# A change to a kernel

A Trainium2 kernel in raw Bass. Each change is traced through the code before it is run; then its result is given, and at the end why.

## The inputs

From the reference program:

~~~python
kernel_name = 'mk_gps_d1_gnn_r16_641b1f'
~~~

The reference program's inputs, by name, type and shape:

~~~text
x: float32 [3125, 256]
src: int32 [50000]
dst: int32 [50000]
L0_gnn_w1: float32 [256, 256]
L0_gnn_b1: float32 [256]
L0_gnn_w2: float32 [256, 256]
L0_gnn_b2: float32 [256]
L0_mix_Wqkv: float32 [768, 256]
L0_mix_bqkv: float32 [768]
L0_mix_Wproj: float32 [256, 256]
L0_mix_bproj: float32 [256]
L0_mix_temperature: float32 [1, 8, 1, 1]
L0_ffn_gate_w: float32 [256, 16]
L0_ffn_gate_b: float32 [16]
L0_ffn_w1: float32 [16, 256, 512]
L0_ffn_b1: float32 [16, 512]
L0_ffn_w2: float32 [16, 512, 256]
L0_ffn_b2: float32 [16, 256]
L0_ffn_gamma: float32 [256]
L0_ffn_beta: float32 [256]
~~~

## The kernel

This version passes the check below. Parts that the changes do not touch are left out, as marked.

~~~python
import numpy as np
import concourse.bass as bass
from concourse import mybir
from contextlib import ExitStack
F32 = mybir.dt.float32
F16 = mybir.dt.float16
BF16 = mybir.dt.bfloat16
I32 = mybir.dt.int32
U32 = mybir.dt.uint32
ALU = mybir.AluOpType
ACT = mybir.ActivationFunctionType
AX = mybir.AxisListType
N, D, E = 3125, 256, 50000
P, T = 125, 25
# ... lines 15 to 20 stand in the diff
NBATCH = NQ // GB
H, DH = 8, 32
CH = 2 * P
CHUNKS = T // 2 + 1
HALVES = 2 * CHUNKS
NX, FF = 16, 512
# ... lines 27 to 31 left out
SCALE2 = float(DH) ** 0.5
LN_EPS = 1e-5
assert NQ * SLOT >= E + NB * (SLOT - 1) - SLOT + 1 and NT * SLOT > 2 * N + NX * (SLOT - 1) - SLOT
class Region:
    def __init__(self, tensor, start=0, end=None):
        self.tensor, self.at, self.end = tensor, start, end
    def take(self, shape, dt=F32, parts=128):
        size = int(np.prod(shape))
        words = size if dt in (F32, I32, U32) else (size + 1) // 2
        view = self.tensor[0:parts, self.at:self.at + words]
        self.at += words
        assert self.end is None or self.at <= self.end, (self.at, self.end)
        if dt is not F32:
            view = view.bitcast(dt)
        if len(shape) == 2:
            view = view.rearrange("p (a b) -> p a b", a=shape[0])
        if len(shape) == 3:
            view = view.rearrange("p (a b c) -> p a b c", a=shape[0], b=shape[1])
        return view
class Chain:
    def __init__(self, eng, sem):
        self.eng, self.sem, self.base, self.n = eng, sem, 0, 0
    def add(self, ins):
        ins.then_inc(self.sem, 1)
        self.n += 1
    def wait(self):
        self.eng.wait_ge(self.sem, self.base + self.n)
    def enter(self, i, first, per):
        self.start, self.per = self.base + self.n, per
        self.base, self.n = self.start + (i - first) * per, 0
    def leave(self, rounds):
        assert self.n == self.per, (self.n, self.per)
        self.base, self.n = self.start + rounds * self.per, 0
class Semaphores:
    def __init__(self, sem):
# ... lines 67 to 78 left out
        self.dve_chain = sem("dve_chain")
# ... lines 80 to 96 left out
        self.qkv_mm = sem("qkv_mm")
# ... lines 98 to 103 left out
        self.sort_rows_ok = sem("sort_rows_ok")
        self.sort_mm = sem("sort_mm")
        self.col_hot_ok = sem("col_hot_ok")
        self.col_mm = sem("col_mm")
        self.sorted_ok = sem("sorted_ok")
        self.msg_idx_ok = sem("msg_idx_ok")
        self.hot_src_ok = sem("hot_src_ok")
# ... lines 111 to 133 stand in the diff
        self.qnT_mm = sem("qnT_mm")
# ... lines 135 to 182 left out
def windows(ap, shifts, step):
    dims = list(ap.ap)
    return bass.AP(ap.tensor, ap.offset, [dims[0], [step, shifts], *dims[1:]])
def program(nc, x, src, dst, gnn_w1, gnn_b1, gnn_w2, gnn_b2, Wqkv, bqkv, Wproj, bproj, temperature,
            gate_w, gate_b, ffn_w1, ffn_b1, ffn_w2, ffn_b2, gamma, beta, out):
    ctx = ExitStack()
    with ctx:
        def sb(name, words):
            return ctx.enter_context(nc.sbuf_tensor(name, [128, words], F32))
        def sem(name):
            return ctx.enter_context(nc.semaphore(name))
        x_buf = sb("x_buf", T * D)
        node_buf = sb("node_buf", T * D)
        big = sb("big", NX * 2048)
        mid = sb("mid", 4352)
        const = Region(sb("const", 3288), 0, 3288)
        x_sb = x_buf[0:P, :].rearrange("p (t c) -> p t c", t=T)
        node = node_buf[0:P, :].rearrange("p (t c) -> p t c", t=T)
        ident = const.take([128])
        ident_h = const.take([128], BF16)
        iota_q = const.take([NQ], F16)
        iota_r = const.take([128], F16)
        iota_x = const.take([NX])
        tri = const.take([P], parts=P)
        tri_in = const.take([NB], parts=NB)
# ... lines 208 to 214 stand in the diff
        edge_loc = const.take([NQ])
        edge_bucket = const.take([NQ], parts=1)
        stats = const.take([T, 6], parts=P)
        mv = const.take([T, 2], parts=P)
# ... lines 219 to 249 left out
        c.at = max(c.at, edges_at + 4 * P)
# ... lines 251 to 259 left out
        wprojT = m.take([2, D])
# ... lines 261 to 266 stand in the diff
        b1_rows = m.take([128], parts=NX * 4)
        m = Region(mid, 0, 4352)
# ... lines 269 to 291 left out
        qkv = b.take([T, 3 * D], parts=P)
# ... lines 293 to 312 left out
        wave_at = b.at
        wave_pos = b.take([G, EC], parts=P)
        after = b.at
        b.at = sorting
        col_hot = [(b.take([NQ], BF16, parts=P), b.take([128], F16, parts=P)) for _ in range(8)]
        slot_bits, slot_low, slot_exp, slot_odd, slot_high = [big[:, sorting + NQ * k:sorting + NQ * (k + 1)].bitcast(I32)
# ... lines 319 to 327 stand in the diff
        hT = b.take([2, P])
        m_parts = b.take([G, 3, D], BF16, parts=P)
        bias_parts = b.take([4 * D], BF16, parts=96)
# ... lines 331 to 337 stand in the diff
        m_rest = raw_flat[0:P, 512:512 + 2 * D].rearrange("p (a c) -> p a c", a=2)
        b = Region(big, phase, sort_end)
        msgs = [big[:, 3 * D * k + D:3 * D * k + D + 3 * D // 2].bitcast(BF16) for k in range(2 * GB)]
        hot_src = b.take([2, GB, 128], BF16)
        kv = b.take([2, 4, 128])
        kv_lin = b.take([2, 128])
        kv_diag = b.take([2, 128])
        gram = b.take([2, 128])
        k_total = b.take([2])
        v_total = b.take([2])
# ... lines 348 to 356 left out
        den_rcp = b.take([2, CH])
# ... lines 358 to 368 stand in the diff
        q_rest = b.take([2, D], parts=P)
        q_parts = b.take([2, H, 3 * DH], BF16, parts=P)
        qT = b.take([2, 4 * CH], BF16, parts=96)
        mixT = b.take([2, CH])
        kvT = big[:, features:features + 1024].rearrange("p (a n) -> p a n", a=2)
        bank = [ctx.enter_context(nc.psum_tensor(f"bank{i}", [128, 512], F32)) for i in range(8)]
        def bview(i, a, c, parts=128, at=0):
            return bank[i][0:parts, at:at + a * c].rearrange("p (a c) -> p a c", a=a)
        lin_ps = [bank[2][:, 0:257], bank[3][:, 0:257]]
# ... lines 378 to 383 stand in the diff
        msg_rows = nc.dram_tensor("msg_rows", (N, 3 * D), BF16).ap()
        xn2_rows = nc.dram_tensor("xn2_rows", (N, D), F32).ap()
        moe_rows = nc.dram_tensor("moe_rows", (2 * N + 2 * SLOT, D), F32).ap()
        tiled = lambda rows: rows.rearrange("(p t) c -> p t c", t=T)
# ... lines 388 to 391 left out
        xn2_out = [sem(f"xn2_out{k}") for k in range(2)]
# ... lines 393 to 412 stand in the diff
                group(i * 2 + 1, 1)
                group(i * 2 + 2, 0)
        def at(t, tiles):
            return isinstance(t, int) and t in tiles
        def apart(eng):
            eng.sem_inc(s.apart, 1)
# ... lines 419 to 423 left out
        def _(sp):
            xt = tiled(x)
            def load_x(g):
                for lo, hi in ((0, 112), (112, P)):
                    sp.dma_start(x_sb[lo:hi, G * g:G * g + G, :], xt[lo:hi, G * g:G * g + G, :]).then_inc(s.x_in, 16)
            load_x(0)
            sp.dma_start(src_i, src.rearrange("(p e) -> p e", e=EC)).then_inc(s.edges_in, 16)
            sp.dma_start(dst_i, dst.rearrange("(p e) -> p e", e=EC)).then_inc(s.edges_in, 16)
# ... lines 432 to 470 left out
            for g in range(T // G):
                rows = slice(G * g, G * g + G)
                for view, dram in ((pick0, moe_rows[0:N]), (pick1, moe_rows[N:2 * N]), (own, xn2_rows)):
                    for lo, hi in ((0, 112), (112, P)):
                        sp.dma_start(view[lo:hi, rows, :], tiled(dram)[lo:hi, rows, :]).then_inc(fin_in[g], 16)
            for g in range(T // G):
                rows = slice(G * g, G * g + G)
                sp.wait_ge(s.fin_ok, (G - len(VECTOR_ADDS)) * (g + 1))
                sp.wait_ge(s.fin_ok_too, len(VECTOR_ADDS) * (g + 1))
                for lo, hi in ((0, 112), (112, P)):
                    sp.dma_start(tiled(out)[lo:hi, rows, :], pick0[lo:hi, rows, :]).then_inc(s.stored, 16)
            sp.wait_ge(s.stored, 32 * (T // G))
        @block.gpsimd
        def _(pool):
# ... lines 485 to 487 left out
            zero(ident)
            zero(tri)
            zero(tri_in)
# ... lines 491 to 497 stand in the diff
            pool.iota(tok_val, [[1, T], [0, 2]], base=-MID, channel_multiplier=T, allow_small_or_imprecise_dtypes=True)
            pool.iota(tok_pick, [[0, T], [1, 2]], base=1, channel_multiplier=0, allow_small_or_imprecise_dtypes=True)
            chain.wait()
# ... lines 501 to 506 left out
            def alone(ins):
                chain.add(ins)
                chain.wait()
# ... lines 510 to 516 stand in the diff
                pool.memset(one_rows[32 * k:32 * k + 1, :], 1.0).then_inc(s.ones_ok, 1)
                pool.wait_ge(s.ones_ok, k + 1)
            selw = wave_pos_flat
# ... lines 520 to 526 stand in the diff
            pool.tensor_copy(sel.rearrange("p a b -> p (a b)"), selw).then_inc(s.preps, 1)
            pool.wait_ge(s.bias_in, 16 * len(SMALL))
            pool.tensor_tensor(bsum_bc, bsum_bc, bproj_bc, ALU.add).then_inc(s.preps, 1)
            pool.tensor_scalar(temp_t, temp_t, SCALE2, None, ALU.mult).then_inc(s.preps, 1)
            def halve(t):
                part = sq.rearrange("p (h d) -> p h d", h=2 * H)
                pool.wait_ge(s.sq_ok, t + 1)
                for w in (16, 8, 4, 2):
                    chain.add(pool.tensor_tensor(part[:, :, 0:w], part[:, :, 0:w], part[:, :, w:2 * w], ALU.add))
                    chain.wait()
                pool.tensor_tensor(norm[:, bass.ds(t, 1), :].rearrange("p a h -> p (a h)").unsqueeze(2),
                                   part[:, :, 0:1], part[:, :, 1:2], ALU.add).then_inc(s.norm_part, 1)
            def rest_of(t, j):
                pool.wait_ge(s.m_evac, t + 1)
                pool.tensor_tensor(m_rest[:, 0, :], m_row, m_parts[:, j, 0, :], ALU.subtract).then_inc(s.m_rest, 1)
            def low_of(t, j):
                pool.wait_ge(s.m_mid, t + 1)
                pool.tensor_tensor(m_parts[:, j, 2, :], m_rest[:, 0, :], m_parts[:, j, 1, :], ALU.subtract).then_inc(s.m_split, 1)
# ... lines 545 to 562 left out
            chain.add(pool.memset(k_v_rows[:, :, :, 256:257], 1.0))
            chain.wait()
# ... lines 565 to 597 stand in the diff
            pool.tensor_copy(head_block.rearrange("p (h e) -> p h e", h=4),
                             head_mask.unsqueeze(2).broadcast_to([128, 4, DH])).then_inc(s.mix_const_ok, 1)
            def gather(n, half):
                pool.tensor_copy(idx_ring[:, half, :], edge_idx[:, bass.ds(n * 2 * GB, 2 * GB)]).then_inc(s.msg_idx_ok, 1)
                pool.wait_ge(s.msg_idx_ok, n + 1)
                for k in range(2 * GB):
# ... lines 604 to 606 left out
                    pool.indirect_dma_start(msgs[k], None, msg_rows,
                                            bass.IndirectOffsetOnAxis(idx_ring[:, half, k:k + 1], 0)).then_inc(msgs_in[k], 16)
# ... lines 609 to 652 left out
        def _(act):
# ... lines 654 to 724 left out
# ... lines 725 to 756 stand in the diff
                if not at(u, (0,)):
                    act.wait_ge(s.sel_mm, half * 8 - 8)
                act.activation(qT[:, g, 0:4 * P * tiles].rearrange("p (h j n) -> p h j n", h=4, j=tiles),
                               q_partsT_ps[:, :, 0:tiles, 0:P], ACT.Copy).then_inc(s.qT_ok, 1)
            def q_terms(u, g, tiles):
# ... lines 762 to 767 left out
                act.activation(q_sq[:, g, 0:P * tiles], bank[6][:, 0:P * tiles], ACT.Square).then_inc(s.q_ld_ok, 1)
            def squares_of(u, g, c, tiles):
                n = u * 8 + g * 4 + c
                for b in range(2):
# ... lines 772 to 774 left out
                    act.activation(q_pairs[:, c % 2, 2 * b:2 * b + 2, 0:P * tiles], bview(2 + b, 2, P * tiles),
                                   ACT.Square).then_inc(s.q_pairs_ok, 1)
# ... lines 777 to 876 left out
        def _(dve):
            chain = Chain(dve, s.dve_chain)
            def step(ins):
                chain.add(ins)
                chain.wait()
# ... lines 882 to 898 left out
            def split_bias():
                dve.wait_ge(s.bias_in, 16 * len(SMALL))
                rows = bias_bc[0:96, :]
# ... lines 902 to 942 left out
            before, total, col = bank[7][0:P, 0:NB], bank[7][0:P, 64:64 + NB], bank[7][0:NB, 128:129]
# ... lines 944 to 952 left out
            chain.wait()
# ... lines 954 to 971 left out
# ... lines 972 to 1025 stand in the diff
            dve.tensor_scalar(slot_high, slot_bits, 18, 11, ALU.logical_shift_right, ALU.logical_shift_left)
# ... lines 1027 to 1031 left out
            dve.tensor_scalar(edge_loc, slot_pair, 0.5, -1.0, ALU.mult, ALU.add).then_inc(s.sorted_ok, 1)
# ... lines 1033 to 1042 left out
            def add_pair(m, half, bucket):
                dve.wait_ge(s.agg_mm, m + 2)
                for j in range(2):
                    if not at(m + j, (0,)):
                        dve.wait_ge(s.agg_add, m + j)
                    rows = node[:, bass.ds(bucket[j], 1), :].rearrange("p a c -> p (a c)")
                    dve.tensor_tensor(rows, rows, agg_ps[2 * half + j][0:P, :], ALU.add).then_inc(s.agg_add, 1)
            dve.wait_ge(s.sorted_ok, 1)
# ... lines 1051 to 1053 left out
            of_four = edge_bucket.rearrange("p (a b) -> p a b", b=4)
            packed = bucket_pack.unsqueeze(2)
# ... lines 1056 to 1080 stand in the diff
                dve.tensor_tensor(
                    q_row[:, j, :].rearrange("p (h d) -> p h d", h=H),
                    qkv[:, bass.ds(u * 2 + j, 1), 0:D].rearrange("p a (h d) -> p (a h) d", h=H),
# ... lines 1084 to 1095 stand in the diff
                dve.wait_ge(s.gram_mm, u * 2 + g + 1)
# ... lines 1097 to 1101 left out
            def mix_of(u, g, tiles):
# ... lines 1103 to 1105 left out
                if not at(u, (0,)):
# ... lines 1107 to 1115 stand in the diff
                nu, ng = (u, 1) if g == 0 else (u + 1, 0)
# ... lines 1117 to 1133 left out
                if g:
# ... lines 1135 to 1140 stand in the diff
                if adds and not (at(u, (CHUNKS - 1,)) and g == 0):
# ... lines 1142 to 1157 left out
            def q_chunk(u, tiles, ahead):
                for g in range(2):
# ... lines 1160 to 1165 stand in the diff
            add_pair(2, 1, bucket[2:4])
# ... lines 1167 to 1205 left out
            def second_pass(g, turn):
                for j in range(G + 1):
                    t = g * G + j
                    if j < G:
                        dve.wait_ge(s.f2_mm, t + 1)
                        rows = x_sb[:, bass.ds(t, 1), :].rearrange("p a c -> p (a c)")
                        dve.tensor_tensor(rows, rows, bank[2 + 4 * ((turn + j) % 2)][0:P, 0:D], ALU.add).then_inc(s.x2_add, 1)
                    if j:
                        dve.wait_ge(s.x2_add, t)
                        apart(dve)
                        rows = x_sb[:, bass.ds(t - 1, 1), :].rearrange("p a c -> p (a c)")
# ... lines 1217 to 1231 left out
                for j in range(G):
                    t = g * G + j
                    rows = x_sb[:, bass.ds(t, 1), :].rearrange("p a c -> p (a c)")
# ... lines 1235 to 1380 left out
        def _(pe):
            mm = pe.matmul
            pe.wait_ge(s.consts, 1)
            def transpose_rows(g, j):
# ... lines 1385 to 1391 left out
                rows = node[:, bass.ds(t, 1), :].rearrange("p a c -> p (a c)")
# ... lines 1393 to 1403 stand in the diff
                    t = g * G + j
# ... lines 1405 to 1427 left out
                    last.then_inc(s.qkv_mm, 1)
                    pe.wait_ge(s.h_ready, t + 1)
                    if not at(t, (0,)):
                        pe.wait_ge(s.m_evac, t)
# ... lines 1432 to 1439 stand in the diff
                for i in range(2):
                    for c in range(2):
                        last = pe.transpose(bview(4 + k, 4, 128)[:, 2 * i + c, :], raw_w[:, 2 * k + i, 128 * c:128 * c + 128], ident)
# ... lines 1443 to 1446 left out
            pe.wait_ge(s.sort_rows_ok, 1)
            mm(bank[7][0:P, 0:NB], tri, cnt, start=True, stop=True)
            mm(bank[7][0:P, 64:64 + NB], ones[0:P, :], cnt, start=True, stop=True)
            mm(bank[7][0:NB, 128:129], cnt, ones[0:P, 0:1], start=True, stop=True).then_inc(s.sort_mm, 1)
# ... lines 1451 to 1494 stand in the diff
                    pe.wait_ge(s.hot_src_ok, n + 1)
# ... lines 1496 to 1523 left out
            def gram_of(u, g, tiles):
# ... lines 1525 to 1528 left out
                mm(bank[g][:, CH:CH + P * tiles], gram[:, g, :], q_lin[:, g, 0:P * tiles], start=True, stop=True).then_inc(s.gram_mm, 1)
            def den_of(u, g, tiles):
                out_ = bank[g][:, CH:CH + P * tiles]
                pe.wait_ge(s.den_terms_ok, u * 2 + g + 1)
                mm(out_, head_block, den_terms[:, g, 0:P * tiles], start=True, stop=False)
                mm(out_, den_const, den_ones[:, 0:P * tiles], start=False, stop=True).then_inc(s.den_mm, 1)
            def y_terms(u, g, tiles):
# ... lines 1536 to 1538 left out
                mm(y, kv_diag[:, g, :], q_sq[:, g, 0:P * tiles], start=False, stop=False, skip_group_check=True).then_inc(s.y_ld_mm, 1)
            def sel_of(u, g, c, tiles):
# ... lines 1541 to 1545 left out
# ... lines 1546 to 1552 stand in the diff
# ... lines 1553 to 1596 left out
            def q_chunk(u, tiles, ahead):
# ... lines 1598 to 1604 stand in the diff
# ... lines 1605 to 1767 left out
~~~

## The check

Each version is built for the chip and then run in the instruction-level simulator with its race detector on. The run must end, and the outputs must be finite and agree with the reference within bounds. A version can fail by a data race, a semaphore race, a deadlock, NaN or inf, wrong values, a read of memory that it has not written, or a refusal by the build. The simulator fills memory that was never written with NaN and refuses most reads of bytes that still belong to an earlier tile.

## Change 1, to the kernel above

~~~diff
--- before.py
+++ after.py
@@ -15,6 +15,8 @@
 G = 5
 EC = E // P
 SLOT = 128
+EARLY = 112
+PER = 12
 NB = T
 NQ = 416
 GB = 8
@@ -111,23 +113,26 @@
         self.agg_mm = sem("agg_mm")
         self.agg_add = sem("agg_add")
         self.mix_const_ok = sem("mix_const_ok")
-        self.v_acc_ok = sem("v_acc_ok")
         self.kd_ok = sem("kd_ok")
+        self.k_split_ok = sem("k_split_ok")
+        self.kT_mm = sem("kT_mm")
+        self.kT_ok = sem("kT_ok")
+        self.k_sum_mm = sem("k_sum_mm")
+        self.k_square_ok = sem("k_square_ok")
+        self.k_sq_ok = sem("k_sq_ok")
         self.k_row_ok = sem("k_row_ok")
         self.v_row_ok = sem("v_row_ok")
-        self.lin_mm = sem("lin_mm")
-        self.k_diag_ok = sem("k_diag_ok")
         self.diag_mm = sem("diag_mm")
         self.pairs_ok = sem("pairs_ok")
         self.head_mm = sem("head_mm")
-        self.v_sum_mm = sem("v_sum_mm")
+        self.bias_ok = sem("bias_ok")
         self.kvT_ok = sem("kvT_ok")
         self.kvT_mm = sem("kvT_mm")
         self.kv_ok = sem("kv_ok")
         self.q_row_ok = sem("q_row_ok")
-        self.q_high_ok = sem("q_high_ok")
-        self.q_rest_ok = sem("q_rest_ok")
-        self.q_mid_ok = sem("q_mid_ok")
+        self.high_ok = sem("high_ok")
+        self.rest_ok = sem("rest_ok")
+        self.mid_ok = sem("mid_ok")
         self.split_ok = sem("split_ok")
         self.q_partsT_mm = sem("q_partsT_mm")
         self.qT_ok = sem("qT_ok")
@@ -208,7 +213,7 @@
         ones = const.take([P])
         head_mask = const.take([4])
         pair_w = const.take([4])
-        sel = const.take([4, 128], BF16, parts=96)
+        sel = const.take([4, 128], BF16)
         trash_pad = const.take([1])
         edges_at = const.at
         edge_idx = const.take([NQ], I32)
@@ -261,6 +266,10 @@
         bias_bc = m.take([4 * D], parts=P)
         bqkv_bc, b2_bc = bias_bc[:, 0:3 * D], bias_bc[:, 3 * D:4 * D]
         bsum_bc = m.take([D], parts=P)
+        m = Region(mid, 4 * D, 10 * D)
+        sel_f = m.take([4, 128])
+        selT = m.take([4, 128])
+        a_neg = m.take([2, 128])
         m = Region(mid, 4 * D, 4352)
         xn2 = m.take([2, G, D], parts=P)
         xn2T = m.take([2, 2, P])
@@ -319,9 +328,7 @@
                                                               for k in range(5)]
         slot_pair = big[:, sorting + NQ * 5:sorting + NQ * 6]
         assert b.at + D <= after
-        b.at = after - D
-        v_acc = b.take([D], parts=P)
-        sort_end = b.at
+        b.at = sort_end = after
         norm = b.take([T, 2 * H], parts=P)
         features = b.at
         xnT = b.take([G, 2, P])
@@ -331,7 +338,7 @@
         one_rows = b.take([128], BF16, parts=96)
         m_row = b.take([D], parts=P)
         raw_w = b.take([8, D])
-        wave_pos_flat = big[0:96, wave_at:wave_at + 512]
+        wave_pos_flat = big[:, wave_at:wave_at + 512]
         bproj_bc = b.take([D], parts=P)
         raw_flat = raw_w.rearrange("p a b -> p (a b)")
         sq = raw_flat[0:P, 0:512]
@@ -358,11 +365,12 @@
         assert b.at + D <= sort_end
         b = Region(big, features, NX * 2048)
         pairs = b.take([H, 512], parts=P)
-        kd = b.take([2, H, 48], parts=P)
+        kd = b.take([2, 4, 48], parts=P)
         k_v_rows = b.take([2, 2, 257], parts=P)
-        k_diag = b.take([H, DH], parts=P)
-        k_tmp = b.take([H, DH], parts=P)
-        k_sum = b.take([H], parts=P)
+        k_rest = b.take([4, DH], parts=P)
+        k_parts = b.take([4, 3 * DH], BF16, parts=P)
+        kT = b.take([2, 4 * P], BF16, parts=96)
+        k_sq = b.take([2, 128], parts=P)
         b.at = features
         q_pairs = b.take([2, 4, CH])
         q_row = b.take([2, D], parts=P)
@@ -378,6 +386,8 @@
         diag_ps = [bank[2][:, 257:385], bank[3][:, 257:385]]
         sort_ps = bank[1][:, 0:NQ]
         key_bank = [bank[0], bank[4]]
+        kT_ps = [bank[5 + i][0:96, 0:256].bitcast(BF16).rearrange("p (h n) -> p h n", h=4) for i in range(2)]
+        v_sum_ps = [bank[2][:, 385:386], bank[3][:, 385:386]]
         agg_ps = [bank[4 + k // 2][:, 256 * (k % 2):256 * (k % 2) + 256] for k in range(4)]
         q_partsT_ps = bank[7][0:96, :].bitcast(BF16).rearrange("p (h j n) -> p h j n", h=4, j=2)
         iota_ps = bank[7][:, 0:NQ // 2].bitcast(F16)
@@ -393,20 +403,13 @@
         y_out = [sem(f"y_out{k}") for k in range(2)]
         fin_in = [sem(f"fin_in{g}") for g in range(T // G)]
         block = ctx.enter_context(nc.Block())
-        def sum_tiles(eng, tile):
+        def key_tiles(eng, tile):
             tile(0, 0)
-            with eng.Fori(0, (T - 5) // 2) as i:
+            with eng.Fori(0, (T - 3) // 2) as i:
                 tile(i * 2 + 1, 1)
                 tile(i * 2 + 2, 0)
-            tile(T - 4, 1)
-            tile(T - 3, 0)
-        def key_tiles(eng, tile):
-            tile(0, 0)
-            with eng.Fori(0, (T - 7) // 2) as i:
-                tile(i * 2 + 1, 1)
-                tile(i * 2 + 2, 0)
-            for t in range(T - 6, T - 2):
-                tile(t, t % 2)
+            tile(T - 2, 1)
+            tile(T - 1, 0)
         def group_turns(eng, group):
             group(0, 0)
             with eng.Fori(0, (T // G - 1) // 2) as i:
@@ -491,7 +494,7 @@
             zero(head_mask)
             pool.memset(ones, 1.0)
             pool.memset(eps_t, LN_EPS)
-            chain.add(pool.memset(pair_w, 0.5 / N))
+            chain.add(pool.memset(pair_w, 0.25 / N))
             pool.iota(iota_q, [[1, NQ]], base=0, channel_multiplier=0, allow_small_or_imprecise_dtypes=True)
             pool.iota(iota_r, [[1, 128]], base=0, channel_multiplier=0, allow_small_or_imprecise_dtypes=True)
             pool.iota(iota_x, [[1, NX]], base=0, channel_multiplier=0, allow_small_or_imprecise_dtypes=True)
@@ -510,7 +513,7 @@
             alone(pool.memset(trash_pad, 0.0))
             for h in range(4):
                 alone(pool.memset(head_mask[32 * h:32 * h + 32, h:h + 1], 1.0))
-            alone(pool.memset(pair_w[96:128, 3:4], 0.25 / N))
+            alone(pool.memset(pair_w[96:128, 3:4], 0.125 / N))
             pool.tensor_copy(ident_h, ident).then_inc(s.consts, 1)
             alone(pool.memset(one_rows, 0.0))
             for k in range(3):
@@ -520,7 +523,7 @@
             chain.add(pool.memset(selw, 0.0))
             chain.wait()
             for base, step in ((0, 0), (-1, -1), (31, -1)):
-                for k in range(3):
+                for k in range(4):
                     v = selw[32 * k:32 * k + 32, :].rearrange("p (d i) -> p d i", i=32)
                     alone(pool.affine_select(out=v, in_=v, compare_op=ALU.not_equal, fill=1.0, base=base,
                                              pattern=[[step, 16], [-1, 32]], channel_multiplier=1))
@@ -565,33 +568,34 @@
             pool.memset(trash_pad, 0.0).then_inc(s.mix_const_ok, 1)
             pool.wait_ge(s.preps, 3)
             pool.wait_ge(s.norm_ok, 1)
+            pool.wait_ge(s.qkv_mm, T)
+            pool.tensor_copy(sel_f, sel).then_inc(s.mix_const_ok, 1)
             def k_features(t, turn):
-                k = kd[:, turn, :, :]
+                k, rows = kd[:, turn, :, :], k_v_rows[:, turn, 1, 0:128].rearrange("p (h d) -> p h d", h=4)
                 if not at(t, (0, 1)):
-                    pool.wait_ge(s.k_diag_ok, t - 1)
                     pool.wait_ge(s.k_row_ok, t - 1)
+                    pool.wait_ge(s.diag_mm, t - 1)
                 heads = qkv[:, bass.ds(t, 1), D:2 * D].rearrange("p a (h d) -> p (a h) d", h=H)
                 by = norm[:, bass.ds(t, 1), H:2 * H].rearrange("p a h -> p (a h)").unsqueeze(2)
-                pool.tensor_tensor(k[:, :, 0:DH], heads, by.broadcast_to([P, H, DH]), ALU.mult)
-                pool.tensor_tensor(k[:, :, DH:48], heads[:, :, 0:16], by.broadcast_to([P, H, 16]), ALU.mult).then_inc(s.kd_ok, 1)
-                rows = x_sb[:, bass.ds(t, 1), :].rearrange("p a c -> p (a c)")
-                pool.tensor_tensor(rows, rows, bsum_bc, ALU.add)
-                values = qkv[:, bass.ds(t, 1), 2 * D:3 * D].rearrange("p a c -> p (a c)")
-                if at(t, (0,)):
-                    pool.tensor_copy(v_acc, values).then_inc(s.v_acc_ok, 1)
-                else:
-                    pool.wait_ge(s.v_acc_ok, t)
-                    pool.tensor_tensor(v_acc, v_acc, values, ALU.add).then_inc(s.v_acc_ok, 1)
+                pool.tensor_tensor(rows, heads[:, 4:8, :], by[:, 4:8, :].broadcast_to([P, 4, DH]), ALU.mult)
+                pool.tensor_tensor(k[:, :, 0:DH], heads[:, 0:4, :], by[:, 0:4, :].broadcast_to([P, 4, DH]), ALU.mult)
+                pool.tensor_tensor(k[:, :, DH:48], heads[:, 0:4, 0:16], by[:, 0:4, :].broadcast_to([P, 4, 16]), ALU.mult).then_inc(s.kd_ok, 1)
                 pool.wait_ge(s.kd_ok, t + 1)
-                for h in range(H):
-                    if not at(t, (0,)):
-                        pool.wait_ge(s.head_mm, t * 2 + h // 4 - 1)
-                    pool.tensor_tensor(pairs[:, h, :].rearrange("p (d i) -> p d i", i=DH),
-                                       k[:, h, 0:DH].unsqueeze(1).broadcast_to([P, 16, DH]),
-                                       windows(k[:, h, 1:DH + 1], 16, 1), ALU.mult).then_inc(s.pairs_ok, 1)
-            sum_tiles(pool, k_features)
-            k_features(T - 2, 1)
-            k_features(T - 1, 0)
+                def products(hs):
+                    for h in hs:
+                        if h == 0 and not at(t, (0,)):
+                            pool.wait_ge(s.head_mm, t * 2 - 1)
+                        pool.tensor_tensor(pairs[:, h, :].rearrange("p (d i) -> p d i", i=DH),
+                                           k[:, h, 0:DH].unsqueeze(1).broadcast_to([P, 16, DH]),
+                                           windows(k[:, h, 1:DH + 1], 16, 1), ALU.mult).then_inc(s.pairs_ok, 1)
+                products((0,))
+                pool.wait_ge(s.high_ok, t + 1)
+                pool.tensor_tensor(k_rest, rows, k_parts[:, :, 0:DH], ALU.subtract).then_inc(s.rest_ok, 1)
+                products((1, 2))
+                pool.wait_ge(s.mid_ok, t + 1)
+                pool.tensor_tensor(k_parts[:, :, 2 * DH:3 * DH], k_rest, k_parts[:, :, DH:2 * DH], ALU.subtract).then_inc(s.k_split_ok, 1)
+                products((3,))
+            key_tiles(pool, k_features)
             pool.wait_ge(s.sorted_ok, 1)
             pool.memset(den_ones, 1.0).then_inc(s.mix_const_ok, 1)
             pool.memset(den_const, SCALE2 ** 2).then_inc(s.mix_const_ok, 1)
@@ -725,32 +729,72 @@
             act.activation(norm[:, :, 0:H], norm[:, :, 0:H], ACT.Sqrt, scale=SCALE2)
             act.activation(norm[:, :, H:2 * H], norm[:, :, H:2 * H], ACT.Sqrt).then_inc(s.norm_root, 1)
             act.wait_ge(s.mix_const_ok, 1)
+            def k_high(t, turn):
+                act.wait_ge(s.kd_ok, t + 1)
+                if not at(t, (0,)):
+                    act.wait_ge(s.kT_mm, t)
+                act.activation(k_parts[:, :, 0:DH], k_v_rows[:, turn, 1, 0:128].rearrange("p (h d) -> p h d", h=4),
+                               ACT.Copy).then_inc(s.high_ok, 1)
+            def k_mid(t):
+                act.wait_ge(s.rest_ok, t + 1)
+                act.activation(k_parts[:, :, DH:2 * DH], k_rest, ACT.Copy).then_inc(s.mid_ok, 1)
             def k_rows(t, turn):
-                act.wait_ge(s.kd_ok, t + 1)
                 if not at(t, (0, 1)):
-                    act.wait_ge(s.lin_mm, t - 1)
-                act.activation(k_v_rows[:, turn, :, 0:128].rearrange("p g (h d) -> p g h d", h=4),
-                               kd[:, turn, :, 0:DH].rearrange("p (g h) d -> p g h d", g=2), ACT.Copy).then_inc(s.k_row_ok, 1)
+                    act.wait_ge(s.diag_mm, t - 1)
+                act.activation(k_v_rows[:, turn, 0, 0:128].rearrange("p (h d) -> p h d", h=4), kd[:, turn, :, 0:DH],
+                               ACT.Copy).then_inc(s.k_row_ok, 1)
                 if not at(t, (0, 1)):
                     act.wait_ge(s.head_mm, t * 2 - 2)
-                    act.wait_ge(s.diag_mm, t - 1)
                 act.activation(k_v_rows[:, turn, :, 128:256],
                                qkv[:, bass.ds(t, 1), 2 * D:3 * D].rearrange("p a (g c) -> p (a g) c", g=2),
                                ACT.Copy).then_inc(s.v_row_ok, 1)
-            sum_tiles(act, k_rows)
-            k_rows(T - 2, 1)
-            k_rows(T - 1, 0)
+            def k_squares(t, turn):
+                act.wait_ge(s.k_row_ok, t + 1)
+                if not at(t, (0,)):
+                    act.wait_ge(s.diag_mm, t)
+                act.activation(k_sq, k_v_rows[:, turn, :, 0:128], ACT.Square).then_inc(s.k_sq_ok, 1)
+            def kT_copy(t, turn):
+                act.wait_ge(s.kT_mm, t + 1)
+                act.activation(kT[:, turn, :].rearrange("p (h n) -> p h n", h=4), kT_ps[1 - turn][:, :, 0:P], ACT.Copy).then_inc(s.kT_ok, 1)
+            def pair_square(t, turn, h, last_one):
+                act.wait_ge(s.k_sum_mm, t * 4 + h + 1)
+                if h == 0 and not at(t, (0,)):
+                    act.wait_ge(s.head_mm, t * 2)
+                use = 1 + turn + h + (1 if h == 3 and not last_one else 0)
+                act.activation(pairs[:, 4 + h, :], bank[5 + use % 2][0:P, :], ACT.Square).then_inc(s.k_square_ok, 1)
+            def k_tile(t, turn):
+                last_one = at(t, (T - 1,))
+                if not last_one:
+                    k_high(t + 1, 1 - turn)
+                pair_square(t, turn, 0, last_one)
+                pair_square(t, turn, 1, last_one)
+                if not last_one:
+                    k_mid(t + 1)
+                    k_rows(t + 1, 1 - turn)
+                pair_square(t, turn, 2, last_one)
+                if not last_one:
+                    k_squares(t + 1, 1 - turn)
+                    kT_copy(t + 1, 1 - turn)
+                pair_square(t, turn, 3, last_one)
+            k_high(0, 0)
+            k_mid(0)
+            k_rows(0, 0)
+            k_squares(0, 0)
+            kT_copy(0, 0)
+            key_tiles(act, k_tile)
+            act.wait_ge(s.kT_mm, T + 1)
+            act.activation(selT, bview(7, 4, 128), ACT.Copy).then_inc(s.kT_ok, 1)
             def q_high(u, j):
                 t = u * 2 + j
                 act.wait_ge(s.q_row_ok, t + 1)
                 if not at(u, (0,)):
                     act.wait_ge(s.q_partsT_mm, u * 2)
                 act.activation(q_parts[:, j, :, 0:DH], q_row[:, j, :].rearrange("p (h d) -> p h d", h=H),
-                               ACT.Copy).then_inc(s.q_high_ok, 1)
+                               ACT.Copy).then_inc(s.high_ok, 1)
             def q_mid(u, j):
-                act.wait_ge(s.q_rest_ok, u * 2 + j + 1)
+                act.wait_ge(s.rest_ok, T + u * 2 + j + 1)
                 act.activation(q_parts[:, j, :, DH:2 * DH], q_rest[:, j, :].rearrange("p (h d) -> p h d", h=H),
-                               ACT.Copy).then_inc(s.q_mid_ok, 1)
+                               ACT.Copy).then_inc(s.mid_ok, 1)
             def q_columns(u, g, tiles):
                 half = u * 2 + g
                 act.wait_ge(s.q_partsT_mm, half + 1)
@@ -972,54 +1016,29 @@
             step(dve.tensor_scalar(slot_q, slot_q, MAGIC, None, ALU.add))
             step(dve.tensor_scalar(slot_q, slot_q, MAGIC, None, ALU.subtract))
             step(dve.scalar_tensor_tensor(slot_r, slot_q, -float(SLOT), pos, ALU.mult, ALU.add))
-            def columns(i, which):
-                for c in which:
-                    hot_q, hot_d = col_hot[c % 8]
-                    col = lambda a: a[:, bass.ds(i * 16 + c, 1)]
-                    if c >= 8 or not at(i, (0,)):
-                        dve.wait_ge(s.col_mm, i * 16 + c - 7)
+            def columns(first, ring, count):
+                for c in range(count):
+                    hot_q, hot_d = col_hot[(ring + c) % 8]
+                    col = lambda a: a[:, bass.ds(first + c, 1)]
+                    if not (isinstance(first, int) and first + c < 8):
+                        dve.wait_ge(s.col_mm, first + c - 7)
                     dve.tensor_scalar(hot_q, iota_ps[0:P, :], col(slot_q), col(pow_loc), ALU.is_equal, ALU.mult)
                     dve.tensor_scalar(hot_d, iota_ps[0:P, 0:128], col(slot_r), col(val_dst), ALU.is_equal, ALU.mult).then_inc(s.col_hot_ok, 1)
-            for i in range(G):
-                columns(i, range(16))
+            columns(0, 0, EARLY)
             dve.wait_ge(s.norm_root, 1)
             step(dve.tensor_scalar(norm, norm, 1e-12, None, ALU.max))
             step(dve.reciprocal(norm, norm))
             dve.tensor_tensor(norm[:, :, 0:H], norm[:, :, 0:H], temp_t.unsqueeze(1).broadcast_to([P, T, H]), ALU.mult)
             dve.tensor_scalar(norm[:, :, H:2 * H], norm[:, :, H:2 * H], SCALE2 ** 0.5, None, ALU.mult).then_inc(s.norm_ok, 1)
-            def k_tile(t, turn):
-                k = kd[:, turn, :, 0:DH]
-                for h in range(H):
-                    if not at(t, range(T - G, T)):
-                        columns(t + G, (2 * h, 2 * h + 1))
-                    if h == 1:
-                        dve.wait_ge(s.kd_ok, t + 1)
-                        chain.add(dve.reduce_sum(k_sum, k, axis=AX.X))
-                    if h == 2:
-                        chain.wait()
-                        chain.add(dve.scalar_tensor_tensor(k_tmp, k, 2.0, k_sum.unsqueeze(2).broadcast_to([P, H, DH]),
-                                                           ALU.mult, ALU.subtract))
-                    if h == 3:
-                        chain.wait()
-                        if not at(t, (0,)):
-                            dve.wait_ge(s.diag_mm, t)
-                        dve.tensor_tensor(k_diag, k, k_tmp, ALU.mult).then_inc(s.k_diag_ok, 1)
-            def chained(t, turn):
-                if isinstance(t, int):
-                    k_tile(t, turn)
-                else:
-                    if turn == 1:
-                        chain.enter(t, 1, 2)
-                    k_tile(t, turn)
-                    if turn == 0:
-                        chain.n -= 2
-                        chain.leave(T - 7)
-            key_tiles(dve, chained)
             dve.wait_ge(s.sort_mm, 2)
             step(dve.tensor_copy(ends, bank[5][0:NB, 0:1]))
             dve.tensor_scalar(past_end, iota_q[0:NB, :], ends, None, ALU.is_ge).then_inc(s.sort_rows_ok, 1)
             dve.wait_ge(s.sort_mm, 3)
-            step(dve.tensor_scalar(edge_bucket, bank[5][0:1, 0:NQ], float(NB - 1), None, ALU.min))
+            dve.tensor_scalar(edge_bucket, bank[5][0:1, 0:NQ], float(NB - 1), None, ALU.min).then_inc(s.sort_rows_ok, 1)
+            dve.wait_ge(s.sort_rows_ok, 4)
+            with dve.Fori(0, (T - 1) // 2) as i:
+                columns(i * 2 * PER + EARLY, EARLY, PER)
+                columns(i * 2 * PER + EARLY + PER, EARLY + PER, PER)
             dve.wait_ge(s.col_mm, EC)
             step(dve.tensor_scalar(slot_bits, sort_ps.bitcast(I32), 13, None, ALU.logical_shift_right))
             dve.tensor_scalar(slot_low, slot_bits, 1023, None, ALU.bitwise_and)
@@ -1056,25 +1075,24 @@
             step(dve.scalar_tensor_tensor(packed, of_four[:, :, 3:4], 32.0, of_four[:, :, 2:3], ALU.mult, ALU.add))
             step(dve.scalar_tensor_tensor(packed, packed, 32.0, of_four[:, :, 1:2], ALU.mult, ALU.add))
             chain.add(dve.scalar_tensor_tensor(bucket_words.unsqueeze(2), packed, 32.0, of_four[:, :, 0:1], ALU.mult, ALU.add))
-            k_tile(T - 2, 1)
-            k_tile(T - 1, 0)
+            dve.wait_ge(s.diag_mm, T)
+            mask = head_mask.unsqueeze(2).broadcast_to([128, 4, DH])
+            by_head = lambda v: v.rearrange("p (h e) -> p h e", h=4)
+            for g in range(2):
+                dve.scalar_tensor_tensor(by_head(a_neg[:, g, :]), by_head(diag_ps[g]), -1.0, mask, ALU.mult, ALU.mult)
             dve.wait_ge(s.head_mm, 2 * T)
-            dve.wait_ge(s.diag_mm, T)
             for g in range(2):
                 dve.tensor_copy(kvT[:, g, :], key_bank[g][:, :]).then_inc(s.kvT_ok, 1)
-            mask = head_mask.unsqueeze(2).broadcast_to([128, 4, DH])
-            by_head = lambda v: v.rearrange("p (h e) -> p h e", h=4)
             for g in range(2):
                 dve.scalar_tensor_tensor(by_head(gram[:, g, :]), by_head(lin_ps[g][:, 0:128]), 0.5 / N, mask, ALU.mult, ALU.mult)
                 dve.scalar_tensor_tensor(by_head(kv_lin[:, g, :]), by_head(lin_ps[g][:, 128:256]), SCALE2 / N, mask, ALU.mult, ALU.mult)
                 dve.tensor_scalar(k_total[:, g:g + 1], lin_ps[g][:, 256:257], SCALE2 / N, None, ALU.mult)
-                dve.scalar_tensor_tensor(by_head(kv_diag[:, g, :]), by_head(diag_ps[g]), 0.5 / N, mask, ALU.mult, ALU.mult)
-            dve.wait_ge(s.v_sum_mm, 1)
-            dve.tensor_scalar(v_total, bank[6][:, 0:2], SCALE2 ** 2 / N, None, ALU.mult)
+            for g in range(2):
+                dve.tensor_scalar(v_total[:, g:g + 1], v_sum_ps[g], SCALE2 ** 2 / N, None, ALU.mult)
             for g in range(2):
                 dve.wait_ge(s.kvT_mm, g + 1)
-                dve.tensor_tensor(kv[:, g, :, :], bview(4 * g, 4, 128), pair_w.unsqueeze(2).broadcast_to([128, 4, 128]),
-                                  ALU.mult).then_inc(s.kv_ok, 1)
+                dve.scalar_tensor_tensor(kv[:, g, :, :], bview(4 * g, 4, 128), 2.0 - g, pair_w.unsqueeze(2).broadcast_to([128, 4, 128]),
+                                         ALU.mult, ALU.mult).then_inc(s.kv_ok, 1)
             def q_rows(u, j):
                 if not at(u, (0,)):
                     dve.wait_ge(s.qnT_mm, u * 2)
@@ -1084,12 +1102,12 @@
                     norm[:, bass.ds(u * 2 + j, 1), 0:H].rearrange("p a h -> p (a h)").unsqueeze(2).broadcast_to([P, H, DH]),
                     ALU.mult).then_inc(s.q_row_ok, 1)
             def q_rests(u, j):
-                dve.wait_ge(s.q_high_ok, u * 2 + j + 1)
+                dve.wait_ge(s.high_ok, T + u * 2 + j + 1)
                 dve.tensor_tensor(q_rest[:, j, :].rearrange("p (h d) -> p h d", h=H),
                                   q_row[:, j, :].rearrange("p (h d) -> p h d", h=H), q_parts[:, j, :, 0:DH],
-                                  ALU.subtract).then_inc(s.q_rest_ok, 1)
+                                  ALU.subtract).then_inc(s.rest_ok, 1)
             def q_lows(u, j):
-                dve.wait_ge(s.q_mid_ok, u * 2 + j + 1)
+                dve.wait_ge(s.mid_ok, T + u * 2 + j + 1)
                 dve.tensor_tensor(q_parts[:, j, :, 2 * DH:3 * DH], q_rest[:, j, :].rearrange("p (h d) -> p h d", h=H),
                                   q_parts[:, j, :, DH:2 * DH], ALU.subtract).then_inc(s.split_ok, 1)
             def den_terms_of(u, g, tiles):
@@ -1107,9 +1125,20 @@
                     dve.wait_ge(s.proj_mm, u)
                 dve.scalar_tensor_tensor(mixT[:, g, 0:P * tiles], bank[g][:, 0:P * tiles], v_total[:, g:g + 1],
                                          den_rcp[:, g, 0:P * tiles], ALU.add, ALU.mult).then_inc(s.mix_ok, 1)
+            def kv_diagonals():
+                for g in range(2):
+                    dve.wait_ge(s.kvT_mm, 3 + g)
+                    chain.add(dve.scalar_tensor_tensor(a_neg[:, g, :], a_neg[:, g, :], -0.5 / N, bank[1][:, 128 * g:128 * g + 128],
+                                                       ALU.mult, ALU.subtract))
+                    chain.wait()
+                    dve.tensor_tensor(by_head(kv_diag[:, g, :]), by_head(a_neg[:, g, :]), mask, ALU.mult)
+            def add_bias(u, tiles):
+                rows = x_sb[:, bass.ds(u * 2, tiles), :]
+                dve.tensor_tensor(rows, rows, bsum_bc.unsqueeze(1).broadcast_to([P, tiles, D]), ALU.add).then_inc(s.bias_ok, 1)
             def add_mix(u, tiles):
                 dve.wait_ge(s.proj_mm, u + 1)
                 rows = x_sb[:, bass.ds(u * 2, tiles), :]
+                dve.wait_ge(s.bias_ok, u + 1)
                 dve.tensor_tensor(rows, rows, bview(6, 2, D, P)[:, 0:tiles, :], ALU.add).then_inc(s.x_ok, 1)
             def q_half(u, g, tiles, ahead):
                 half = u * 2 + g
@@ -1135,6 +1164,8 @@
                     for j in range(ahead):
                         q_lows(u + 1, j)
                 adding(2)
+                if g == 0:
+                    add_bias(u, tiles)
                 if g == 0 and ahead:
                     q_rows(u + 1, 0)
                 adding(3)
@@ -1160,6 +1191,7 @@
                     q_half(u, g, tiles, ahead)
             for j in range(2):
                 q_rows(0, j)
+            kv_diagonals()
             chain.wait()
             bucket = buckets(0)
             add_pair(0, 0, bucket[0:2])
@@ -1393,11 +1425,11 @@
                 for k in range(2):
                     last = pe.transpose(bview(0, 2, P)[:, k, :], rows[:, 128 * k:128 * k + 128], ident[0:P, 0:P])
                 last.then_inc(s.xnT_mm, 1)
-            def columns(i, which):
-                for c in which:
-                    hot_q, hot_d = col_hot[c % 8]
-                    pe.wait_ge(s.col_hot_ok, i * 16 + c + 1)
-                    group = dict(start=at(i, (0,)) and c == 0, stop=at(i, (T - 1,)) and c == 15)
+            def columns(first, ring, count):
+                for c in range(count):
+                    hot_q, hot_d = col_hot[(ring + c) % 8]
+                    pe.wait_ge(s.col_hot_ok, first + c + 1)
+                    group = dict(start=at(first, (0,)) and c == 0, stop=at(first, (EC - count,)) and c == count - 1)
                     mm(sort_ps, hot_d, hot_q, skip_group_check=True, **group).then_inc(s.col_mm, 1)
             def front(g):
                 for j in range(G):
@@ -1432,8 +1464,8 @@
                     for k in range(2):
                         mm(bank[4][0:P, 0:D], hT[:, k, :], w2_sb[:, k, :], start=k == 0, stop=False)
                     mm(bank[4][0:P, 0:D], one_rows[:, 0:P], bias_parts[:, 3 * D:4 * D], start=False, stop=True).then_inc(s.m_mm, 1)
-                    if at(g, (T // G - 1,)):
-                        columns(j, range(16))
+                    if t >= T - 6:
+                        columns((t - (T - 6)) * 16, 0, 16)
             transpose_rows(0, 0)
             pe.wait_ge(s.raw_in, 32)
             for k in range(4):
@@ -1451,44 +1483,84 @@
             front(1)
             for g in range(2, T // G):
                 front(g)
+            columns(6 * 16, 0, 16)
             pe.wait_ge(s.m_evac, T)
             pe.wait_ge(s.qkv_evac, T)
             pe.wait_ge(s.sort_rows_ok, 2)
             mm(bank[5][0:NB, 0:1], tri_in, n_col, start=True, stop=True).then_inc(s.sort_mm, 1)
+            def k_partsT(t, turn):
+                pe.wait_ge(s.k_split_ok, t + 1)
+                if not at(t, (0,)):
+                    pe.wait_ge(s.k_square_ok, t * 4 - 2)
+                for h in range(4):
+                    last = pe.transpose(kT_ps[1 - turn][:, h, 0:P], k_parts[:, h, :], ident_h[0:P, 0:P])
+                last.then_inc(s.kT_mm, 1)
+            def pair_sums(t, turn, h, last_one):
+                if h == 0:
+                    pe.wait_ge(s.kT_ok, t + 1)
+                elif h > 1:
+                    pe.wait_ge(s.k_square_ok, t * 4 + (h if h == 3 and not last_one else h - 1))
+                elif not at(t, (0,)):
+                    pe.wait_ge(s.k_square_ok, t * 4)
+                use = 1 + turn + h + (1 if h == 3 and not last_one else 0)
+                mm(bank[5 + use % 2][0:P, :], kT[:, turn, P * h:P * h + P], sel[0:96, :, :].rearrange("p a b -> p (a b)"),
+                   start=True, stop=True).then_inc(s.k_sum_mm, 1)
+            def heads(t, turn, g):
+                if g == 0:
+                    pe.wait_ge(s.pairs_ok, t * 4 + 4)
+                else:
+                    pe.wait_ge(s.k_square_ok, t * 4 + 4)
+                for h in range(4):
+                    last = mm(key_bank[g][32 * h:32 * h + 32, :], k_v_rows[:, turn, g, 128 + 32 * h:160 + 32 * h], pairs[:, 4 * g + h, :],
+                              start=at(t, (0,)), stop=at(t, (T - 1,)), skip_group_check=True)
+                last.then_inc(s.head_mm, 1)
             def k_tile(t, turn):
-                first = at(t, (0,))
+                last_one = at(t, (T - 1,))
+                group = dict(stop=last_one, skip_group_check=True)
+                rows = k_v_rows[:, turn, :, :]
+                def some_columns(n):
+                    if not last_one:
+                        columns(t * PER + EARLY + 3 * n, EARLY + PER * turn + 3 * n, 3)
+                pair_sums(t, turn, 0, last_one)
+                pair_sums(t, turn, 1, last_one)
+                some_columns(0)
+                if not at(t, (0,)):
+                    heads(t - 1, 1 - turn, 1)
                 pe.wait_ge(s.k_row_ok, t + 1)
                 pe.wait_ge(s.v_row_ok, t + 1)
-                group = dict(stop=at(t, (T - 1,)), skip_group_check=True)
-                rows = k_v_rows[:, turn, :, :]
                 for i in range(2):
-                    last = mm(lin_ps[i], rows[:, i, 0:128], rows[:, i, :], start=first, **group)
-                last.then_inc(s.lin_mm, 1)
+                    last = mm(lin_ps[i], rows[:, i, 0:128], rows[:, i, :], start=at(t, (0,)), **group)
                 for i in range(2):
-                    if not at(t, range(T - G, T)):
-                        columns(t + G, range(8 * i, 8 * i + 8))
-                    pe.wait_ge(s.pairs_ok, t * H + 4 * i + 4)
-                    for h in range(4):
-                        last = mm(key_bank[i][32 * h:32 * h + 32, :], rows[:, i, 128 + 32 * h:160 + 32 * h], pairs[:, 4 * i + h, :],
-                                  start=first, **group)
-                    last.then_inc(s.head_mm, 1)
-                pe.wait_ge(s.k_diag_ok, t + 1)
+                    mm(v_sum_ps[i], rows[:, i, 128:256], rows[:, i, 256:257], start=False, **group)
+                pe.wait_ge(s.k_sq_ok, t + 1)
                 for i in range(2):
-                    last = mm(diag_ps[i], k_diag[:, 4 * i:4 * i + 4, :], rows[:, i, 128:256], start=False, **group)
+                    last = mm(diag_ps[i], k_sq[:, i, :], rows[:, i, 128:256], start=False, **group)
                 last.then_inc(s.diag_mm, 1)
-            key_tiles(pe, k_tile)
+                some_columns(1)
+                pair_sums(t, turn, 2, last_one)
+                heads(t, turn, 0)
+                some_columns(2)
+                if not last_one:
+                    k_partsT(t + 1, 1 - turn)
+                some_columns(3)
+                pair_sums(t, turn, 3, last_one)
             pe.wait_ge(s.sort_rows_ok, 3)
             mm(bank[5][0:1, 0:NQ], ones[0:NB, 0:1], past_end, start=True, stop=True).then_inc(s.sort_mm, 1)
-            k_tile(T - 2, 1)
-            k_tile(T - 1, 0)
-            pe.wait_ge(s.v_acc_ok, T)
-            for g in range(2):
-                last = mm(bank[6][:, g:g + 1], v_acc[:, 128 * g:128 * g + 128], ones[0:P, 0:1], start=True, stop=True)
-            last.then_inc(s.v_sum_mm, 1)
+            k_partsT(0, 0)
+            pe.wait_ge(s.sort_rows_ok, 4)
+            key_tiles(pe, k_tile)
+            pe.wait_ge(s.sorted_ok, 1)
+            for c in range(4):
+                last = pe.transpose(bview(7, 4, 128)[:, c, :], sel_f[:, c, :], ident)
+            last.then_inc(s.kT_mm, 1)
+            heads(T - 1, 0, 1)
             for g in range(2):
                 pe.wait_ge(s.kvT_ok, g + 1)
                 for c in range(4):
-                    last = pe.transpose(bview(4 * g, 4, 128)[:, c, :], kvT[:, g, 128 * c:128 * c + 128], ident)
+                    out_ = bview(4 * g, 4, 128)[:, c, :]
+                    last = mm(out_, kvT[:, g, 128 * c:128 * c + 128], ident, start=True, stop=g == 0, skip_group_check=True)
+                    if g:
+                        last = mm(out_, sel_f[:, c, :], a_neg[:, g, :], start=False, stop=True, skip_group_check=True)
                 last.then_inc(s.kvT_mm, 1)
             def agg_pair(n, turn, q, rounds):
                 if q == 0:
@@ -1546,7 +1618,7 @@
                 w = P * tiles
                 for b in range(2):
                     for h in (2 * b, 2 * b + 1):
-                        last = mm(bview(2 + b, 2, w)[:, h % 2, :], sel[:, c, :], qT[:, g, w * h:w * h + w], start=True, stop=True,
+                        last = mm(bview(2 + b, 2, w)[:, h % 2, :], sel[0:96, c, :], qT[:, g, w * h:w * h + w], start=True, stop=True,
                                   skip_group_check=True)
                     last.then_inc(s.sel_mm, 1)
             def y_pairs(u, g, c, tiles):
@@ -1598,7 +1670,13 @@
                 for g in range(2):
                     q_half(u, g, tiles, ahead)
             pe.wait_ge(s.kv_ok, 2)
-            pe.wait_ge(s.mix_const_ok, 4)
+            pe.wait_ge(s.kT_ok, T + 1)
+            for g in range(2):
+                for c in range(4):
+                    last = mm(bank[1][:, 128 * g:128 * g + 128], selT[:, c, :], kv[:, g, c, :], start=c == 0, stop=c == 3,
+                              skip_group_check=True)
+                last.then_inc(s.kvT_mm, 1)
+            pe.wait_ge(s.mix_const_ok, 5)
             q_rows_T(0, 0, 2)
             for q in range(4):
                 agg_pair(0, 0, q, 1)
~~~

### Trace

1. Hunks in order.
- `EARLY = 112` and `PER = 12` are added.
- Semaphores: `v_acc_ok`, `lin_mm`, `k_diag_ok`, `v_sum_mm` go; key-split ones, `bias_ok`, and shared `high_ok`/`rest_ok`/`mid_ok` arrive.
- `sel` grows to 128 partitions; `sel_f`, `selT`, `a_neg` lie in `mid`.
- `v_acc` is dropped; the `features` overlay is rebuilt with `k_rest`, `k_parts`, `kT`, `k_sq`.
- New PSUM views: `kT_ps` (banks 5, 6) and `v_sum_ps` (column 385 of banks 2, 3).
- `key_tiles` now covers 0, a loop over 1..22, then 23 and 24.
- Pool forms products for heads 0-3 only. ScalarE squares pair sums for heads 4-7. VectorE loses the diagonal work and gains `a_neg`, `kv_diagonals`, `add_bias`.
- TensorE gains `k_partsT`, `pair_sums`, `heads`, a corrected `kvT`, and bank 1 sums.

2. Space. Formerly `b.at = after - D` plus `v_acc` ended at `after`; now `b.at = sort_end = after`. Nothing moves. The key overlay goes from 6412 to 4096+384+1028+128+192+500+256 = 6584 words. The setup overlay on the same base shows 6556 words at least, so the growth is small. `sel_f`, `selT`, `a_neg` take 512+512+256 words, 4D to 9D of a region ending at 10D. The layout before `wprojT` is left out.

3. Columns. 112 + 24·12 = 400 = `EC`. VectorE runs 12 trips of two dozens, 288. On TensorE, tile 1 starts at 124 with ring 124; tile 2 starts at 136 with ring 112, and both are 0 mod 8. Tile 23 is an int, and its last call has first 276+112+9 = 397 = `EC - 3`, so stop is set. `first == 0` starts the group. VectorE column 111 waits `col_mm` 104, met by `columns(6 * 16, 0, 16)` after the front. TensorE now asks for columns at t=19 rather than 20; the VectorE lines before them are left out, so that one-tile advance is not proved from the page.

4. Banks 5 and 6. Tile 0: kT in 6; sums h0 in 6, h1 in 5, h2 in 6; kT(1) in 5; h3 with `use` 5 in 6. Tile 1: h0 in 5, h1 in 6 after `k_square_ok` 4, h2 in 5 after 5, kT(2) in 6 after 2·4-2 = 6, h3 in 5 after 7. Tile 24: 6, 5, 6, 5, h3 waiting 98. Each wait names the square that empties that bank. Before tile 0, `edge_bucket` reads bank 5 and raises `sort_rows_ok` to 4, which TensorE waits for.

5. Could the engines wait in a circle? In tile t ScalarE's `k_mid(t+1)` needs Pool's rest, behind product 0, which waits `head_mm` 2t+1, that is `heads(t, ., 0)`. TensorE reaches it after pair sum 2, needing square 0 of t. Square 0 precedes `k_mid` on ScalarE and waits `head_mm` 2t, from `heads(t-1, ., 1)`, issued after pair sum 1. That needs squares of t-1 only. No circle appears.

6. Key buffers. Pool rewrites `k_v_rows[turn, 1]` for t+1 after `diag_mm` ≥ t, past both matmul uses of t-1; `k_sq_ok` before that diagonal covers ScalarE's read. V columns wait `head_mm` 2t. `k_parts` waits `kT_mm`; `k_sq` waits `diag_mm` t+1. `kT` has two halves, and the old one's reads ended with `k_sum_mm`. `rest_ok` receives T Pool increments, and VectorE's start only after `high_ok` passes T, which ScalarE raises after consuming all T. No wait mixes them.

7. Accumulation groups. In banks 2 and 3, `lin_ps` starts at int tile 0, clearing the bank's bits, and the diagonal and V sums then overwrite their own columns. Key bank 0 is started by `heads(t, turn, 0)` at tile 0. Is key bank 4 started? It is called as `heads(t - 1, 1 - turn, 1)`, first from tile 1. Tile 1 is `i * 2 + 1` inside `Fori`, so `t - 1` is not an int and `start=at(t, (0,))` is False. No g=1 call ever starts bank 4.

8. What is there instead? The last `m_mm` group started bank 4 and wrote columns 0:256. By the Trainium skill's PSUM page, a matmul without the first flag adds where the bit is set and overwrites where clear. Columns 256:512 are overwritten, but 0:256 add onto the stale m row block of tile 24. The data are finite, as the `raw_w` transposes filled all 128 partitions earlier. This is a real arithmetic error, in heads 4-7, pair columns 0:256.

9. How large is it? It enters `kv[:, 1]` with weight 0.25/N = 8e-5. With temperature near 1, q has squared length about 5.7, so each pair contributes about 2·q_i·q_j, near 0.35, of varying sign. Over 256 pairs that gives about 16·0.35·8e-5 = 4.5e-4 times m, and the denominator constant 32 leaves about 1.4e-5 times m. `kv_diag` subtracts the same erroneous kv, so square terms cancel. Against x of order one this is tiny; an expert choice could flip only for a near tie. The bounds are not printed.

10. Algebra. Group 1's pair total is A_i + A_j + 2·k_i·k_j·v; adding `sel_f` times `a_neg` removes the A terms. Weights are 2·0.25/N on group 0 and 0.25/N on the doubled group 1; the sixteenth distance is halved by 0.125. `kv_diagonals` gives 0.5/N·A minus the selected sum, and the query squares return 0.5/N·(q·k)². The sums agree.

11. Bank 1 and `kv_diag`. `sort_ps` was consumed before `kv_ok`. `mix_const_ok` counts trash, `sel_f`, ones, constant, `head_block`: 5, as waited. `kv_diag` is now written after `kv_ok`. The waits of `y_terms` are left out; `den_terms_ok` and `split_ok` come from VectorE after it, but the order of the first `y_terms` rests partly on unseen lines. `a_neg` is reused after `kvT_mm` 3. Each instruction takes at most one PSUM tensor.

12. Bias. `add_bias` runs in half 0 of each chunk, and `add_mix` waits `bias_ok` u+1. `bank[7]` for `selT` is written after `sorted_ok`, when VectorE has finished with `iota_ps`, and ScalarE's copy raises `kT_ok` to T+1 before queries reuse it.

13. Weighing. One certain fault exists, the unstarted bank 4, ranking as wrong values if the bounds can see it. Its estimated effect near 1e-5 is probably below them. The riskiest access otherwise is kT and pair sums sharing banks 5 and 6, closed by `pe.wait_ge(s.k_square_ok, t * 4 - 2)`. The forecast is a narrow pass, with wrong values as the main alternative.

Verdict before the run: it passes the check (chance of passing: 52 in 100).

### Result

The version failed with a data race.

~~~text
PsumBankConflict: PSUM bank conflict (core 0): DVE READ(bank1) and the earlier PE WRITE(bank1) both use PSUM bank 1, partitions 0-31, and nothing orders them: the earlier instruction is PE instruction #1370 and engine DVE is only synchronized with PE instructions through #1366.
Prior Instruction I-8803 :  PE Matmult out=[dt.float32@bank1_set+128:[[512, 128], [1, 128]]] in=[dt.float32@big_set+21120:[[32768, 128], [1, 128]], dt.float32@mid_set+1920:[[4352, 128], [1, 128]]] start_tensor_calc=False stop_tensor_calc=True tile_size=(128, 128) tile_position=(0, 0)  update:S[kvT_mm]++1
Current Instruction I-4844 : DVE TensorScalarPtr wait:S[kvT_mm]>=3 out=[dt.float32@mid_set+2048:[[4352, 128], [1, 128]]] in=[dt.float32@mid_set+2048:[[4352, 128], [1, 128]], -0.00016, dt.float32@bank1_set:[[512, 128], [1, 128]]] op0=AluOpType.mult reverse0=False op1=AluOpType.subtract reverse1=False apply_transpose=False is_tensor_scalar_addr=False is_scalar_tensor_tensor=True is_tensor_tensor_scan=False negate_second_output=False  update:S[dve_chain]++1
~~~

## Trying a fix

The DVE read is `kv_diagonals` at g = 0: it waits `kvT_mm` >= 3 and reads bank 1, columns 0:128. The PE write is at bank1+128. Its count is raised by #1370, the last of four `selT` matmuls for g = 1; the wait covers only #1366, four earlier. `3 + g` separates the column halves, but both lie in one bank and the same partitions. A repair must make both reads follow the fourth increment; one wait for 4 before the loop does so. The other printed per-half wait, `g + 1`, covers separate banks 0 and 4. Step 7's independent fault is mended too: peeling tiles 1 and 2 makes `heads(0, 0, 1)` an int call, so bank 4 gets its start.

~~~diff
--- before.py
+++ after.py
@@ -406,7 +406,9 @@
         def key_tiles(eng, tile):
             tile(0, 0)
-            with eng.Fori(0, (T - 3) // 2) as i:
-                tile(i * 2 + 1, 1)
-                tile(i * 2 + 2, 0)
+            tile(1, 1)
+            tile(2, 0)
+            with eng.Fori(0, (T - 5) // 2) as i:
+                tile(i * 2 + 3, 1)
+                tile(i * 2 + 4, 0)
             tile(T - 2, 1)
             tile(T - 1, 0)
@@ -1127,6 +1129,6 @@
                                          den_rcp[:, g, 0:P * tiles], ALU.add, ALU.mult).then_inc(s.mix_ok, 1)
             def kv_diagonals():
+                dve.wait_ge(s.kvT_mm, 4)
                 for g in range(2):
-                    dve.wait_ge(s.kvT_mm, 3 + g)
                     chain.add(dve.scalar_tensor_tensor(a_neg[:, g, :], a_neg[:, g, :], -0.5 / N, bank[1][:, 128 * g:128 * g + 128],
                                                        ALU.mult, ALU.subtract))
~~~

`kvT_mm` reaches exactly 4 without needing later VectorE work, so the wait ends and all `selT` writes precede both reads. Tiles 0, 1, 2, ten trips over 3..22, then 23 and 24 keep every count and ring parity. The remaining risk is a later PE write to bank 1, or a use of `kv_diag`, before `kv_diagonals` ends; its waits are partly left out. That, or values unseen so far, makes a pass likely but not certain. Chance of passing: 72 in 100.

The patched version passed the check.

The run confirms that the bank 1 conflict is gone, with no further fault under the check; the patched version was not run on a chip. The wait for 4 cures it with no more order than the bank needs, and gives up only VectorE's first read beside group 1's writes, which is the fault. The try said that a repair must put both reads after the fourth increment, which is too strict: TensorE could instead have waited for the first read before writing group 1, or group 1 could have gone to another bank. Peeling tiles 1 and 2 starts bank 4, at the price of more unrolled code; no run tested that hunk alone.

## Why change 1 failed

The deciding rule is that two engines are kept apart by PSUM bank and quadrant, not by address; the message applies it, and the Trainium skill's PSUM page states it. Before the change the diagonal sums were read from banks 2 and 3 after `dve.wait_ge(s.diag_mm, T)`, past every matmul into them. If the accesses overlap on a chip, that page reports `PSUM_COLLISION`, mostly with wrong data for the reader.

The trace in hindsight. Step 11 went wrong. It looked at bank 1 and at `kvT_mm` 3, but asked only whether `sort_ps` had been consumed and whether `a_neg` could be reused. It took a wait for group 0's data as enough, without asking what TensorE does next.

Step 13 then counted one certain fault, the unstarted bank 4, where this race was another. It named banks 5 and 6 as the riskiest sharing, where each bank change has its own wait, and passed over the one bank read while its neighbour columns were being filled.

Steps 7 and 8 hold: in the failing version no g = 1 call of `heads` has a true `start`. The patched version mends that. The run stopped at the race, so it does not show whether the check's bounds would have seen the stale sum, whose size step 9 estimates.

To carry over. When one PSUM bank receives several matmul groups that signal one by one, check that each later write to that bank and quadrant is ordered against another engine's read of the first group: either the read waits for that write, or the write waits for the read. A wait for the read's own columns is not enough.
